# A change to a kernel

A Trainium2 kernel in Tile for eight cores. Each change is traced through the code before it is run; then its result is given, and at the end why.

## The inputs

From the reference program:

~~~python
kernel_name = 'mk_flamingo_gated_d1_seqx_r8_244991'
~~~

The reference program's inputs, by name, type and shape, before any split over the cores:

~~~text
x: bfloat16 [2, 512, 128]
ctx_768: bfloat16 [2, 154, 96]
g_xattn: bfloat16 [1]
g_ffn: bfloat16 [1]
L0_xattn_Wq: bfloat16 [128, 128]
L0_xattn_bq: bfloat16 [128]
L0_xattn_Wk: bfloat16 [96, 128]
L0_xattn_bk: bfloat16 [128]
L0_xattn_Wv: bfloat16 [96, 128]
L0_xattn_bv: bfloat16 [128]
L0_xattn_Wo: bfloat16 [128, 128]
L0_xattn_bo: bfloat16 [128]
L0_ffn_gate_w: bfloat16 [128, 8]
L0_ffn_w1: bfloat16 [8, 128, 512]
L0_ffn_b1: bfloat16 [8, 512]
L0_ffn_w2: bfloat16 [8, 512, 128]
L0_ffn_b2: bfloat16 [8, 128]
~~~

## The kernel

This version passes the check below.

~~~python
from concourse import mybir
BF = mybir.dt.bfloat16
F16 = mybir.dt.float16
F32 = mybir.dt.float32
AF = mybir.ActivationFunctionType
OP = mybir.AluOpType
AX = mybir.AxisListType
ET = mybir.EngineType
def input_shard_spec():
    return {
        "x": ("core_a", ("core_b", "hbm"), None),
        "ctx_768": ("core_a", None, None),
    }
def kernel(tc, ins, outs):
    nc = tc.nc
    out = outs[0]
    pe, dve, act, pool, sp = nc.tensor, nc.vector, nc.scalar, nc.gpsimd, nc.sync
    with tc.sbuf_pool(name="sb", bufs=1) as sb, tc.psum_pool(name="ps", bufs=1) as ps:
        def S(shape, dt, name):
            return sb.tile(shape, dt, name=name)
        def P(shape, dt, name, bank):
            return ps.tile(shape, dt, name=name, offset=bank * 2048)
        ident = S([128, 128], BF, "ident")
        onesb = S([128, 128], BF, "onesb")
        cmat = S([128, 128], BF, "cmat")
        x_s = S([128, 128], BF, "x_s")
        c_s = S([77, 192], BF, "c_s")
        wk = S([97, 128], BF, "wk")
        wv = S([97, 128], BF, "wv")
        wq = S([128, 128], BF, "wq")
        wo = S([128, 128], BF, "wo")
        bq = S([128, 1], BF, "bq")
        bqf = S([128, 1], F32, "bqf")
        bo = S([128, 1], BF, "bo")
        gw = S([128, 8], BF, "gw")
        g2 = S([128, 2], BF, "g2")
        w1 = S([128, 8, 512], BF, "w1")
        w2 = S([128, 8, 4, 128], BF, "w2")
        b1z = S([128, 512], BF, "b1z")
        b2z = S([128, 128], BF, "b2z")
        eps = S([128, 1], F32, "eps")
        cT = S([97, 256], BF, "cT")
        Vm = S([128, 4, 160], F16, "Vm")
        Vr = S([128, 544], F16, "Vr")
        OM = S([128, 160], F16, "OM")
        OR = S([128, 544], F16, "OR")
        ohP = S([128, 4, 32], F16, "ohP")
        mask = S([128, 4], F32, "mask")
        w1_d = ins["L0_ffn_w1"].rearrange("e d h -> d e h")
        w2_d = ins["L0_ffn_w2"].rearrange("e (p c) d -> p e (c d)", c=4)
        Km = [S([128, 128], F16, f"Km{j}") for j in range(4)]
        Pm = [S([128, 4, 128], BF, f"Pm{j}") for j in range(5)]
        sc = float(8 ** -0.5)
        M = S([128, 264], F16, "M")
        KmR = S([128, 4, 32], F16, "KmR")
        with tc.manual_schedule(engines={ET.PE, ET.Activation, ET.DVE, ET.Pool, ET.SP}):
            act.preload_act_table_set("natural_log_exp_and_others")
            dve.memset(onesb[:], 1.0)
            sp.dma_start(out=x_s[:], in_=ins["x"][0, :, :])
            sp.dma_start(out=wq[:], in_=ins["L0_xattn_Wq"][:, :])
            sp.dma_start(out=c_s[:], in_=ins["ctx_768"][0, :, :].rearrange("(p t) d -> p (t d)", t=2))
            sp.dma_start(out=wk[0:96, :], in_=ins["L0_xattn_Wk"][:, :])
            sp.dma_start(out=bq[:], in_=ins["L0_xattn_bq"][:].unsqueeze(1))
            sp.dma_start(out=wv[0:96, :], in_=ins["L0_xattn_Wv"][:, :])
            sp.dma_start(out=g2[:, 0:1], in_=ins["g_xattn"][:].unsqueeze(0).to_broadcast([128, 1]))
            sp.dma_start(out=g2[:, 1:2], in_=ins["g_ffn"][:].unsqueeze(0).to_broadcast([128, 1]))
            sp.dma_start(out=wo[:], in_=ins["L0_xattn_Wo"][:, :])
            pool.affine_select(ident[:], onesb[:], pattern=[[-1, 128]], compare_op=OP.is_equal, fill=0.0, base=0, channel_multiplier=1)
            pool.dma_start(out=wk[96:97, :], in_=ins["L0_xattn_bk"][:].unsqueeze(0))
            pool.dma_start(out=wv[96:97, :], in_=ins["L0_xattn_bv"][:].unsqueeze(0))
            pool.memset(b1z[:], -1e30)
            pool.dma_start(out=gw[:], in_=ins["L0_ffn_gate_w"][:, :])
            pool.dma_start(out=bo[:], in_=ins["L0_xattn_bo"][:].unsqueeze(1))
            for g in range(4):
                (sp, pool)[g % 2].dma_start(out=b1z[34 * g : 34 * g + 2, :], in_=ins["L0_ffn_b1"][2 * g : 2 * g + 2, :])
            pool.dma_start(out=b2z[0:8, :], in_=ins["L0_ffn_b2"][:, :])
            pool.memset(OR[:], 0.0)
            for g in range(4):
                pool.memset(OR[32 * g : 32 * g + 26, :].rearrange("p (c f) -> p c f", f=136)[:, :, 32 * g : 32 * g + 8], 1.0)
            pool.memset(ohP[:], 0.0)
            for i in range(4):
                e = slice(2 * i, 2 * i + 2)
                sp.dma_start(out=w1[:, e, :], in_=w1_d[:, e, :])
                sp.dma_start(out=w2[:, e, :, :].rearrange("p e c d -> p e (c d)"), in_=w2_d[:, e, :])
            dve.memset(eps[:], 1e-5)
            dve.memset(cT[:], 0.0)
            dve.memset(cT[96:97, 0:128], 1.0)
            dve.memset(cT[96:97, 128:256].rearrange("p (g k) -> p g k", g=4)[:, :, 0:26], 1.0)
            dve.memset(Vm[:], 0.0)
            dve.memset(OM[:], 0.0)
            dve.memset(OM[:].rearrange("p (j f) -> p j f", f=40)[:, :, 0:8], 1.0)
            dve.memset(Vr[:], 0.0)
            dve.tensor_reduce(mask[:], ident[:].rearrange("p (q j d) -> p j q d", q=4, j=4), AX.XY, OP.add)
            act.activation(cmat[:], ident[:], AF.Copy, bias=-1.0 / 128)
            act.activation(M[:, 0:128], ident[:], AF.Copy, bias=-1.0 / 128)
            act.activation(M[:, 136:264], ident[:], AF.Copy)
            def dummy(k, t):
                for _ in range(k):
                    pe.matmul(t, lhsT=onesb[:], rhs=onesb[:])
            p_R = P([128, 4, 128], F32, "p_R", 4)
            p_d = p_R[:, 0, :]
            dummy(14, p_d)
            p_xT = P([128, 128], BF, "p_xT", 0)
            pe.transpose(p_xT[:], x_s[:], ident[:])
            st1 = S([128, 6], F32, "st1")
            ag1 = S([128, 2], F32, "ag1")
            dve.bn_stats(st1[:], x_s[:])
            dve.bn_aggr(ag1[:], st1[:])
            xT = S([128, 128], BF, "xT")
            dummy(2, p_d)
            act.activation(xT[:], p_xT[:], AF.Copy)
            p_cs = P([128, 128], F32, "p_cs", 3)
            pe.matmul(p_cs[:], lhsT=onesb[:], rhs=wq[:])
            ln1 = S([128, 1], F32, "ln1")
            rs1 = S([128, 1], F32, "rs1")
            act.activation(ln1[:], ag1[:, 1:2], AF.Ln, bias=eps[:])
            ncs = S([128, 128], F32, "ncs")
            act.activation(ncs[:], p_cs[:], AF.Copy, scale=-1.0)
            act.activation(rs1[:], ln1[:], AF.Exp, scale=-0.5)
            p_XW = P([128, 128], F32, "p_XW", 2)
            dummy(1, p_d)
            pe.matmul(p_XW[:], lhsT=xT[:], rhs=wq[:])
            p_cT = P([96, 160], BF, "p_cT", 1)
            pe.transpose(p_cT[:, 0:77], c_s[:, 0:96], ident[0:77, 0:77])
            pe.transpose(p_cT[:, 80:157], c_s[:, 96:192], ident[0:77, 0:77])
            XW = S([128, 128], F16, "XW")
            dve.scalar_tensor_tensor(XW[:], ncs[:], ag1[:, 0:1], p_XW[:], OP.mult, OP.add)
            dg1 = S([128, 128], F16, "dg1")
            dve.tensor_scalar(dg1[:], ident[:], rs1[:], None, OP.mult)
            cTv = p_cT[:].rearrange("p (t k) -> p t k", t=2)
            act.activation(cT[0:96, 0:128].rearrange("p (t k) -> p t k", t=2), cTv[:, :, 0:64], AF.Copy)
            act.activation(
                cT[0:96, 128:256].rearrange("p (g k) -> p g k", g=4)[:, :, 0:26].rearrange("p g (t k) -> p g t k", t=2),
                cTv[:, :, 64:77].unsqueeze(1).to_broadcast([96, 4, 2, 13]),
                AF.Copy,
            )
            p_Q = P([128, 128], F32, "p_Q", 5)
            p_K = P([128, 160], F32, "p_K", 7)
            dummy(5, p_d)
            pe.matmul(p_K[:, 0:128], lhsT=wk[:], rhs=cT[:, 0:128], skip_group_check=True)
            pe.matmul(p_Q[:], lhsT=XW[:], rhs=dg1[:])
            pe.matmul(p_K[:, 128:160], lhsT=wk[:], rhs=cT[:, 128:160], skip_group_check=True)
            act.activation(bqf[:], bq[:], AF.Copy)
            QT = S([128, 128], F16, "QT")
            act.activation(QT[:], p_Q[:], AF.Identity, bias=bqf[:])
            for j in range(2):
                dve.tensor_scalar(Km[j][:], p_K[:, 0:128], mask[:, j : j + 1], None, OP.mult)
            p_V = P([128, 256], F32, "p_V", 6)
            dummy(2, p_d)
            pe.matmul(p_V[:, 0:128], lhsT=cT[:, 0:128], rhs=wv[:])
            pe.matmul(p_V[:, 128:256], lhsT=cT[:, 128:256], rhs=wv[:])
            p_S = P([128, 4, 512], F32, "p_S", 0)
            def scores(j0):
                for j in (j0, j0 + 1):
                    for q in range(4):
                        s = slice(32 * q, 32 * q + 32)
                        pe.matmul(p_S[:, q, 128 * j : 128 * j + 128], lhsT=Km[j][s, 0:128], rhs=QT[s, :])
            p_O = P([128, 128], F32, "p_O", 5)
            p_Z = P([128, 128], F32, "p_Z", 6)
            def exp(j):
                if j < 4:
                    act.activation(Pm[j][:], p_S[:, :, 128 * j : 128 * j + 128], AF.Exp, scale=sc)
                else:
                    act.activation(Pm[4][:], p_R[:], AF.Exp, scale=sc)
            def values(j):
                if j < 4:
                    kw = dict(start=j == 0, stop=j == 3, skip_group_check=True)
                    for q in range(4):
                        s = slice(32 * q, 32 * q + 32)
                        pe.matmul(p_Z[s, :], lhsT=OM[:, 32 * j : 32 * j + 32], rhs=Pm[j][:, q, :], **kw)
                    for q in range(4):
                        s = slice(32 * q, 32 * q + 32)
                        pe.matmul(p_O[s, :], lhsT=Vm[:, q, 32 * j : 32 * j + 32], rhs=Pm[j][:, q, :], **kw)
                else:
                    kw = dict(start=False, stop=False, skip_group_check=True)
                    for c in range(4):
                        pe.matmul(p_Z[:], lhsT=OR[:, 128 * c : 128 * c + 128], rhs=Pm[4][:, c, :], **kw)
                        pe.matmul(p_O[:], lhsT=Vr[:, 128 * c : 128 * c + 128], rhs=Pm[4][:, c, :], **kw)
            ga = S([128, 2], F32, "ga")
            gsn = S([128, 2], F32, "gsn")
            gt = S([128, 2], F32, "gt")
            ge = S([128, 2], F32, "ge")
            gd = S([128, 2], F32, "gd")
            gr = S([128, 2], F32, "gr")
            gn = S([128, 2], F32, "gn")
            woT = S([128, 128], BF, "woT")
            WoM = S([128, 264], F16, "WoM")
            boM = S([1, 264], F16, "boM")
            dummy(2, p_d)
            scores(0)
            exp(0)
            dve.tensor_copy(
                Vm[:].rearrange("p q (j f) -> p q j f", f=40)[:, :, :, 0:8],
                p_V[:, 0:128].rearrange("p (q j d) -> p q j d", q=4, j=4),
            )
            dve.scalar_tensor_tensor(
                KmR[:],
                p_K[:, 128:160].unsqueeze(1).to_broadcast([128, 4, 32]),
                1.0,
                mask[:].unsqueeze(2).to_broadcast([128, 4, 32]),
                OP.mult,
                OP.mult,
            )
            for j in range(2, 4):
                dve.tensor_scalar(Km[j][:], p_K[:, 0:128], mask[:, j : j + 1], None, OP.mult)
            for c in range(4):
                for g in range(4):
                    s = slice(32 * g, 32 * g + 32)
                    pe.matmul(p_R[s, c, :], lhsT=KmR[s, c, :], rhs=QT[s, :], tile_position=(32 * g, 32 * g))
            exp(1)
            for g in range(4):
                s = slice(32 * g, 32 * g + 32)
                o = Vr[s, :].rearrange("p (c f) -> p c f", f=136)[:, :, 32 * g : 32 * g + 8]
                i = p_V[s, 128 + 32 * g : 160 + 32 * g].rearrange("p (c d) -> p c d", c=4)
                dve.tensor_copy(o, i)
            p_oT = P([128, 128], BF, "p_oT", 7)
            pe.transpose(p_oT[:], wo[:], ident[:])
            dve.tensor_copy(woT[:], p_oT[:])
            dve.scalar_tensor_tensor(ga[:], g2[:], -1.0, g2[:], OP.mult, OP.max)
            dve.tensor_scalar(gsn[:], g2[:], 0.0, 2.0, OP.is_ge, OP.mult)
            values(0)
            p_g = P([128, 8], F32, "p_g", 7)
            pe.matmul(p_g[:], lhsT=cmat[:], rhs=gw[:])
            dve.tensor_scalar(M[:, 128:136], p_g[:], 0.5, None, OP.mult)
            exp(4)
            act.activation(ge[:], ga[:], AF.Exp, scale=-2.0)
            scores(2)
            values(1)
            exp(2)
            dve.tensor_scalar(gd[:], ge[:], 1.0, None, OP.add)
            dve.tensor_scalar(gn[:], ge[:], -1.0, 1.0, OP.mult, OP.add)
            dve.reciprocal(gr[:], gd[:])
            dve.scalar_tensor_tensor(gn[:], gsn[:], -1.0, gn[:], OP.add, OP.mult)
            dve.tensor_tensor(gt[:], gn[:], gr[:], OP.mult)
            p_wm = P([128, 264], F32, "p_wm", 7)
            pe.matmul(p_wm[:], lhsT=woT[:], rhs=M[:])
            dve.tensor_scalar(WoM[:], p_wm[:], gt[:, 0:1], None, OP.mult)
            p_bo = P([1, 264], F32, "p_bo", 4)
            pe.matmul(p_bo[:], lhsT=bo[:], rhs=M[:])
            dve.tensor_scalar(boM[:], p_bo[:], gt[0:1, 0:1], None, OP.mult)
            values(4)
            exp(3)
            values(2)
            p_h = [P([128, 4, 128], F32, f"p_h{i}", i) for i in range(4)]
            p_d = p_h[3][:, 0, :]
            values(3)
            lnZ = S([128, 128], F32, "lnZ")
            rZ = S([128, 128], F32, "rZ")
            oT = S([128, 128], F16, "oT")
            act.activation(lnZ[:], p_Z[:], AF.Ln)
            act.activation(rZ[:], lnZ[:], AF.Exp, scale=-1.0)
            dve.tensor_tensor(oT[:], p_O[:], rZ[:], OP.mult)
            p_C = P([128, 128], F32, "p_C", 7)
            p_X = P([128, 136], F32, "p_X", 4)
            for t, c in ((p_C, slice(0, 128)), (p_X, slice(128, 264))):
                pe.matmul(t[:], lhsT=xT[:], rhs=M[:, c], start=True, stop=False)
                pe.matmul(t[:], lhsT=onesb[0:1, :], rhs=boM[:, c], start=False, stop=False)
            dummy(6, p_d)
            for t, c in ((p_C, slice(0, 128)), (p_X, slice(128, 264))):
                pe.matmul(t[:], lhsT=oT[:], rhs=WoM[:, c], start=False, stop=True)
            dummy(16, p_d)
            sq = S([128, 128], F32, "sq")
            ssq = S([128, 1], F32, "ssq")
            ln2 = S([128, 1], F32, "ln2")
            rs2 = S([128, 1], F32, "rs2")
            act.activation(sq[:], p_C[:], AF.Square, accum_out=ssq[:])
            act.activation(ln2[:], ssq[:], AF.Ln, scale=1.0 / 128, bias=eps[:])
            x1 = S([128, 128], F16, "x1")
            act.activation(x1[:], p_C[:], AF.Copy)
            act.activation(rs2[:], ln2[:], AF.Exp, scale=-0.5)
            act.preload_act_table_set("gelu_and_others")
            mx = S([128, 1], F32, "mx")
            oh = S([128, 8], F32, "oh")
            mA = S([128, 2], F32, "mA")
            dve.tensor_reduce(mx[:], p_X[:, 0:8], AX.X, OP.max)
            dve.tensor_scalar(oh[:], p_X[:, 0:8], mx[:], None, OP.is_equal)
            dve.tensor_reduce(mA[:], oh[:].rearrange("p (i t) -> p t i", t=2), AX.X, OP.max)
            dve.tensor_copy(ohP[:, :, 0:8], oh[:].unsqueeze(1).to_broadcast([128, 4, 8]))
            p_oh = P([128, 128], F32, "p_oh", 7)
            pe.matmul(p_oh[:], lhsT=ohP[:].rearrange("p g e -> p (g e)"), rhs=ident[:])
            dg2 = [S([128, 128], F16, f"dg2{t}") for t in range(2)]
            xnT = [S([128, 128], F16, f"xnT{t}") for t in range(2)]
            for t in range(2):
                dve.tensor_scalar(dg2[t][:], ident[:], rs2[:], mA[:, t : t + 1], OP.mult, OP.mult)
            p_n = [P([128, 128], F32, f"p_n{t}", (5, 6)[t]) for t in range(2)]
            for t in range(2):
                pe.matmul(p_n[t][:], lhsT=x1[:], rhs=dg2[t][:])
            ohT = S([128, 128], F16, "ohT")
            dve.tensor_copy(ohT[:], p_oh[:])
            for t in range(2):
                dve.tensor_copy(xnT[t][:], p_n[t][:])
            b1v = b1z[:].rearrange("p (m c) -> p m c", c=4)
            for c in range(4):
                for i in range(4):
                    s = slice(32 * i, 32 * i + 8)
                    pe.matmul(p_h[i][:, c, :], lhsT=b1v[s, :, c], rhs=ohT[s, :], start=c == 0, stop=False, skip_group_check=True)
            hx = S([128, 1], F32, "hx")
            dve.scalar_tensor_tensor(hx[:], mx[:], -1.0, rs2[:], OP.mult, OP.mult)
            th = S([128, 8], F32, "th")
            act.activation(th[:], p_X[:, 0:8], AF.Tanh, scale=rs2[:], bias=hx[:])
            td = S([128, 8], F32, "td")
            tr = S([128, 8], F32, "tr")
            te = S([128, 8], F32, "te")
            ts = S([128, 1], F32, "ts")
            tw = S([128, 1], F32, "tw")
            sg = S([128, 1], F32, "sg")
            gAB = S([128, 2], F32, "gAB")
            x1r = S([128, 128], F32, "x1r")
            dve.tensor_copy(x1r[:], p_X[:, 8:136])
            dve.tensor_scalar(td[:], th[:], -1.0, 1.0, OP.mult, OP.add)
            dve.reciprocal(tr[:], td[:])
            dve.scalar_tensor_tensor(te[:], th[:], 1.0, tr[:], OP.add, OP.mult)
            dve.tensor_reduce(ts[:], te[:], AX.X, OP.add)
            dve.reciprocal(tw[:], ts[:])
            dve.tensor_tensor(sg[:], tw[:], gt[:, 1:2], OP.mult)
            dve.tensor_scalar(gAB[:], mA[:], sg[:], None, OP.mult)
            p_B = P([128, 128], F32, "p_B", 7)
            base = S([128, 128], F32, "base")
            h = []
            for i in range(4):
                for t in range(2):
                    w1v = w1[:, 2 * i + t, :].rearrange("p (m c) -> p m c", c=4)
                    for c in range(4):
                        pe.matmul(p_h[i][:, c, :], lhsT=w1v[:, :, c], rhs=xnT[t][:], start=False, stop=t == 1 and c == 3, skip_group_check=True)
                hi = S([128, 4, 128], BF, f"h{i}")
                act.activation(hi[:], p_h[i][:], AF.Gelu)
                h.append(hi)
            pe.matmul(p_B[:], lhsT=ohT[0:8, :], rhs=b2z[0:8, :])
            dve.scalar_tensor_tensor(base[:], p_B[:], sg[:], x1r[:], OP.mult, OP.add)
            p_Y = [P([128, 128], F32, f"p_Y{t}", (5, 6)[t]) for t in range(2)]
            for i, t in ((0, 0), (0, 1), (1, 0), (1, 1), (2, 0), (3, 0), (2, 1), (3, 1)):
                for c in range(4):
                    pe.matmul(p_Y[t][:], lhsT=h[i][:, c, :], rhs=w2[:, 2 * i + t, c, :], start=i == 0 and c == 0, stop=i == 3 and c == 3)
            accA = S([128, 128], F32, "accA")
            acc = S([128, 128], BF, "mine")
            dve.scalar_tensor_tensor(accA[:], p_Y[0][:], gAB[:, 0:1], base[:], OP.mult, OP.add)
            dve.scalar_tensor_tensor(acc[:], p_Y[1][:], gAB[:, 1:2], accA[:], OP.mult, OP.add)
        every = S([128, 1024], BF, "every")
        with tc.collective(replica_groups=[list(range(8))], shared_outs=[every[:]], sems=1) as cc:
            (recv,) = cc.sems
            cc.remote_dma_broadcast_einops(every[:], acc[:], remote_sem=recv, repeat="R (p f) d -> S (R p) (f d)", sizes={"f": 8})
            cc.wait_inc(recv, 16, acquire=[every[:]])
        nc.sync.dma_start(out=out[:, :, :].flatten().rearrange("(p f) -> p f", p=128), in_=every[:])
~~~

## The check

Each version is built for the chip and then run in the instruction-level simulator with its race detector on. The run must end, and the outputs must be finite and agree with the reference within bounds. A version can fail by a data race, a semaphore race, a deadlock, NaN or inf, wrong values, a read of memory that it has not written, or a refusal by the build. The simulator fills memory that was never written with NaN and refuses most reads of bytes that still belong to an earlier tile. Tile gives a tile its slot at its first write; tiles of one tag take their slots in the order in which the code first writes them, while other ready work may be reordered; a deadlock over slots is found when the kernel is built.

## Change 1, to the kernel above

~~~diff
--- before.py
+++ after.py
@@ -29,8 +29,8 @@
         wv = S([97, 128], BF, "wv")
         wq = S([128, 128], BF, "wq")
         wo = S([128, 128], BF, "wo")
-        bq = S([128, 1], BF, "bq")
-        bqf = S([128, 1], F32, "bqf")
+        bq = S([1, 128], BF, "bq")
+        tie = S([1, 8], BF, "tie")
         bo = S([128, 1], BF, "bo")
         gw = S([128, 8], BF, "gw")
         g2 = S([128, 2], BF, "g2")
@@ -41,11 +41,13 @@
         eps = S([128, 1], F32, "eps")
         cT = S([97, 256], BF, "cT")
         Vm = S([128, 4, 160], F16, "Vm")
-        Vr = S([128, 544], F16, "Vr")
+        Vr = S([128, 4, 32], F16, "Vr")
         OM = S([128, 160], F16, "OM")
-        OR = S([128, 544], F16, "OR")
+        OR = S([128, 32], F16, "OR")
         ohP = S([128, 4, 32], F16, "ohP")
         mask = S([128, 4], F32, "mask")
+        mr = S([128, 4], F32, "mr")
+        mrd = S([128, 32], F32, "mrd")
         w1_d = ins["L0_ffn_w1"].rearrange("e d h -> d e h")
         w2_d = ins["L0_ffn_w2"].rearrange("e (p c) d -> p e (c d)", c=4)
         Km = [S([128, 128], F16, f"Km{j}") for j in range(4)]
@@ -60,7 +62,7 @@
             sp.dma_start(out=wq[:], in_=ins["L0_xattn_Wq"][:, :])
             sp.dma_start(out=c_s[:], in_=ins["ctx_768"][0, :, :].rearrange("(p t) d -> p (t d)", t=2))
             sp.dma_start(out=wk[0:96, :], in_=ins["L0_xattn_Wk"][:, :])
-            sp.dma_start(out=bq[:], in_=ins["L0_xattn_bq"][:].unsqueeze(1))
+            sp.dma_start(out=bq[:], in_=ins["L0_xattn_bq"][:].unsqueeze(0))
             sp.dma_start(out=wv[0:96, :], in_=ins["L0_xattn_Wv"][:, :])
             sp.dma_start(out=g2[:, 0:1], in_=ins["g_xattn"][:].unsqueeze(0).to_broadcast([128, 1]))
             sp.dma_start(out=g2[:, 1:2], in_=ins["g_ffn"][:].unsqueeze(0).to_broadcast([128, 1]))
@@ -73,10 +75,13 @@
             pool.dma_start(out=bo[:], in_=ins["L0_xattn_bo"][:].unsqueeze(1))
             for g in range(4):
                 (sp, pool)[g % 2].dma_start(out=b1z[34 * g : 34 * g + 2, :], in_=ins["L0_ffn_b1"][2 * g : 2 * g + 2, :])
-            pool.dma_start(out=b2z[0:8, :], in_=ins["L0_ffn_b2"][:, :])
             pool.memset(OR[:], 0.0)
             for g in range(4):
-                pool.memset(OR[32 * g : 32 * g + 26, :].rearrange("p (c f) -> p c f", f=136)[:, :, 32 * g : 32 * g + 8], 1.0)
+                pool.memset(OR[32 * g : 32 * g + 26, 8 * g : 8 * g + 8], 1.0)
+            for e in range(8):
+                pool.memset(tie[:, e : e + 1], -e * 2.0**-24)
+            pool.memset(b2z[:], 0.0)
+            pool.dma_start(out=b2z[0:8, :], in_=ins["L0_ffn_b2"][:, :])
             pool.memset(ohP[:], 0.0)
             for i in range(4):
                 e = slice(2 * i, 2 * i + 2)
@@ -89,8 +94,9 @@
             dve.memset(Vm[:], 0.0)
             dve.memset(OM[:], 0.0)
             dve.memset(OM[:].rearrange("p (j f) -> p j f", f=40)[:, :, 0:8], 1.0)
-            dve.memset(Vr[:], 0.0)
             dve.tensor_reduce(mask[:], ident[:].rearrange("p (q j d) -> p j q d", q=4, j=4), AX.XY, OP.add)
+            dve.tensor_reduce(mr[:], ident[:].rearrange("p (r k) -> p r k", r=4), AX.X, OP.add)
+            dve.tensor_copy(mrd[:].rearrange("p (r d) -> p r d", r=4), mr[:].unsqueeze(2).to_broadcast([128, 4, 8]))
             act.activation(cmat[:], ident[:], AF.Copy, bias=-1.0 / 128)
             act.activation(M[:, 0:128], ident[:], AF.Copy, bias=-1.0 / 128)
             act.activation(M[:, 136:264], ident[:], AF.Copy)
@@ -107,15 +113,15 @@
             dve.bn_stats(st1[:], x_s[:])
             dve.bn_aggr(ag1[:], st1[:])
             xT = S([128, 128], BF, "xT")
-            dummy(2, p_d)
             act.activation(xT[:], p_xT[:], AF.Copy)
             p_cs = P([128, 128], F32, "p_cs", 3)
+            dummy(1, p_d)
             pe.matmul(p_cs[:], lhsT=onesb[:], rhs=wq[:])
             ln1 = S([128, 1], F32, "ln1")
             rs1 = S([128, 1], F32, "rs1")
             act.activation(ln1[:], ag1[:, 1:2], AF.Ln, bias=eps[:])
-            ncs = S([128, 128], F32, "ncs")
-            act.activation(ncs[:], p_cs[:], AF.Copy, scale=-1.0)
+            csm = S([128, 128], F32, "csm")
+            dve.tensor_tensor(csm[:], p_cs[:], ag1[:, 0:1].to_broadcast([128, 128]), OP.mult)
             act.activation(rs1[:], ln1[:], AF.Exp, scale=-0.5)
             p_XW = P([128, 128], F32, "p_XW", 2)
             dummy(1, p_d)
@@ -124,7 +130,7 @@
             pe.transpose(p_cT[:, 0:77], c_s[:, 0:96], ident[0:77, 0:77])
             pe.transpose(p_cT[:, 80:157], c_s[:, 96:192], ident[0:77, 0:77])
             XW = S([128, 128], F16, "XW")
-            dve.scalar_tensor_tensor(XW[:], ncs[:], ag1[:, 0:1], p_XW[:], OP.mult, OP.add)
+            dve.tensor_tensor(XW[:], p_XW[:], csm[:], OP.subtract)
             dg1 = S([128, 128], F16, "dg1")
             dve.tensor_scalar(dg1[:], ident[:], rs1[:], None, OP.mult)
             cTv = p_cT[:].rearrange("p (t k) -> p t k", t=2)
@@ -135,20 +141,21 @@
                 AF.Copy,
             )
             p_Q = P([128, 128], F32, "p_Q", 5)
-            p_K = P([128, 160], F32, "p_K", 7)
-            dummy(5, p_d)
-            pe.matmul(p_K[:, 0:128], lhsT=wk[:], rhs=cT[:, 0:128], skip_group_check=True)
-            pe.matmul(p_Q[:], lhsT=XW[:], rhs=dg1[:])
-            pe.matmul(p_K[:, 128:160], lhsT=wk[:], rhs=cT[:, 128:160], skip_group_check=True)
-            act.activation(bqf[:], bq[:], AF.Copy)
+            p_K = P([128, 128], F32, "p_K", 7)
+            p_V = P([128, 288], F32, "p_V", 6)
+            pe.matmul(p_Q[:], lhsT=bq[:], rhs=onesb[0:1, :], start=True, stop=False)
+            dummy(4, p_d)
+            pe.matmul(p_K[:], lhsT=wk[:], rhs=cT[:, 0:128])
+            pe.matmul(p_Q[:], lhsT=XW[:], rhs=dg1[:], start=False, stop=True)
             QT = S([128, 128], F16, "QT")
-            act.activation(QT[:], p_Q[:], AF.Identity, bias=bqf[:])
-            for j in range(2):
-                dve.tensor_scalar(Km[j][:], p_K[:, 0:128], mask[:, j : j + 1], None, OP.mult)
-            p_V = P([128, 256], F32, "p_V", 6)
-            dummy(2, p_d)
-            pe.matmul(p_V[:, 0:128], lhsT=cT[:, 0:128], rhs=wv[:])
-            pe.matmul(p_V[:, 128:256], lhsT=cT[:, 128:256], rhs=wv[:])
+            act.activation(QT[:], p_Q[:], AF.Copy)
+            def keys(j):
+                dve.scalar_tensor_tensor(Km[j][:], p_K[:], 1.0, mask[:, j : j + 1].to_broadcast([128, 128]), OP.mult, OP.mult)
+            keys(0)
+            keys(1)
+            pe.matmul(p_V[:, 256:288], lhsT=wk[:], rhs=cT[:, 128:160], skip_group_check=True)
+            pe.matmul(p_V[:, 0:128], lhsT=cT[:, 0:128], rhs=wv[:], skip_group_check=True)
+            pe.matmul(p_V[:, 128:256], lhsT=cT[:, 128:256], rhs=wv[:], skip_group_check=True)
             p_S = P([128, 4, 512], F32, "p_S", 0)
             def scores(j0):
                 for j in (j0, j0 + 1):
@@ -174,8 +181,11 @@
                 else:
                     kw = dict(start=False, stop=False, skip_group_check=True)
                     for c in range(4):
-                        pe.matmul(p_Z[:], lhsT=OR[:, 128 * c : 128 * c + 128], rhs=Pm[4][:, c, :], **kw)
-                        pe.matmul(p_O[:], lhsT=Vr[:, 128 * c : 128 * c + 128], rhs=Pm[4][:, c, :], **kw)
+                        s = slice(32 * c, 32 * c + 32)
+                        pe.matmul(p_Z[s, :], lhsT=OR[:], rhs=Pm[4][:, c, :], **kw)
+                    for c in range(4):
+                        s = slice(32 * c, 32 * c + 32)
+                        pe.matmul(p_O[s, :], lhsT=Vr[:, c, :], rhs=Pm[4][:, c, :], **kw)
             ga = S([128, 2], F32, "ga")
             gsn = S([128, 2], F32, "gsn")
             gt = S([128, 2], F32, "gt")
@@ -186,61 +196,73 @@
             woT = S([128, 128], BF, "woT")
             WoM = S([128, 264], F16, "WoM")
             boM = S([1, 264], F16, "boM")
+            Mlo = S([128, 8], BF, "Mlo")
+            WoMlo = S([128, 8], BF, "WoMlo")
             dummy(2, p_d)
             scores(0)
             exp(0)
-            dve.tensor_copy(
-                Vm[:].rearrange("p q (j f) -> p q j f", f=40)[:, :, :, 0:8],
-                p_V[:, 0:128].rearrange("p (q j d) -> p q j d", q=4, j=4),
-            )
             dve.scalar_tensor_tensor(
                 KmR[:],
-                p_K[:, 128:160].unsqueeze(1).to_broadcast([128, 4, 32]),
+                p_V[:, 256:288].unsqueeze(1).to_broadcast([128, 4, 32]),
                 1.0,
                 mask[:].unsqueeze(2).to_broadcast([128, 4, 32]),
                 OP.mult,
                 OP.mult,
             )
-            for j in range(2, 4):
-                dve.tensor_scalar(Km[j][:], p_K[:, 0:128], mask[:, j : j + 1], None, OP.mult)
-            for c in range(4):
-                for g in range(4):
-                    s = slice(32 * g, 32 * g + 32)
-                    pe.matmul(p_R[s, c, :], lhsT=KmR[s, c, :], rhs=QT[s, :], tile_position=(32 * g, 32 * g))
+            keys(2)
+            keys(3)
+            dve.tensor_copy(
+                Vm[:].rearrange("p q (j f) -> p q j f", f=40)[:, :, :, 0:8],
+                p_V[:, 0:128].rearrange("p (q j d) -> p q j d", q=4, j=4),
+            )
+            dve.scalar_tensor_tensor(
+                Vr[:],
+                p_V[:, 128:256].rearrange("p (c f) -> p c f", c=4),
+                1.0,
+                mrd[:].unsqueeze(1).to_broadcast([128, 4, 32]),
+                OP.mult,
+                OP.mult,
+            )
+            for i in range(4):
+                for c in range(4):
+                    r = (c + i) % 4
+                    pe.matmul(
+                        p_R[32 * r : 32 * r + 32, c, :],
+                        lhsT=KmR[32 * c : 32 * c + 32, r, :],
+                        rhs=QT[32 * c : 32 * c + 32, :],
+                        tile_position=(32 * c, 32 * r),
+                    )
             exp(1)
-            for g in range(4):
-                s = slice(32 * g, 32 * g + 32)
-                o = Vr[s, :].rearrange("p (c f) -> p c f", f=136)[:, :, 32 * g : 32 * g + 8]
-                i = p_V[s, 128 + 32 * g : 160 + 32 * g].rearrange("p (c d) -> p c d", c=4)
-                dve.tensor_copy(o, i)
-            p_oT = P([128, 128], BF, "p_oT", 7)
-            pe.transpose(p_oT[:], wo[:], ident[:])
-            dve.tensor_copy(woT[:], p_oT[:])
+            p_oT = P([128, 136], F32, "p_oT", 7)
+            pe.matmul(p_oT[:, 0:128], lhsT=wo[:], rhs=ident[:], skip_group_check=True)
+            pe.matmul(p_oT[:, 128:136], lhsT=cmat[:], rhs=gw[:], skip_group_check=True)
+            values(0)
+            scores(2)
+            exp(4)
+            exp(2)
+            dve.tensor_copy(woT[:], p_oT[:, 0:128])
+            dve.tensor_scalar(M[:, 128:136], p_oT[:, 128:136], 0.5, None, OP.mult)
+            dve.scalar_tensor_tensor(Mlo[:], p_oT[:, 128:136], 0.5, M[:, 128:136], OP.mult, OP.subtract)
             dve.scalar_tensor_tensor(ga[:], g2[:], -1.0, g2[:], OP.mult, OP.max)
             dve.tensor_scalar(gsn[:], g2[:], 0.0, 2.0, OP.is_ge, OP.mult)
-            values(0)
-            p_g = P([128, 8], F32, "p_g", 7)
-            pe.matmul(p_g[:], lhsT=cmat[:], rhs=gw[:])
-            dve.tensor_scalar(M[:, 128:136], p_g[:], 0.5, None, OP.mult)
-            exp(4)
             act.activation(ge[:], ga[:], AF.Exp, scale=-2.0)
-            scores(2)
             values(1)
-            exp(2)
             dve.tensor_scalar(gd[:], ge[:], 1.0, None, OP.add)
             dve.tensor_scalar(gn[:], ge[:], -1.0, 1.0, OP.mult, OP.add)
             dve.reciprocal(gr[:], gd[:])
             dve.scalar_tensor_tensor(gn[:], gsn[:], -1.0, gn[:], OP.add, OP.mult)
             dve.tensor_tensor(gt[:], gn[:], gr[:], OP.mult)
+            values(4)
             p_wm = P([128, 264], F32, "p_wm", 7)
-            pe.matmul(p_wm[:], lhsT=woT[:], rhs=M[:])
+            pe.matmul(p_wm[:], lhsT=woT[:], rhs=M[:], start=True, stop=False, skip_group_check=True)
+            pe.matmul(p_wm[:, 128:136], lhsT=woT[:], rhs=Mlo[:], start=False, stop=True, skip_group_check=True)
             dve.tensor_scalar(WoM[:], p_wm[:], gt[:, 0:1], None, OP.mult)
+            dve.scalar_tensor_tensor(WoMlo[:], p_wm[:, 128:136], gt[:, 0:1], WoM[:, 128:136], OP.mult, OP.subtract)
+            exp(3)
+            values(2)
             p_bo = P([1, 264], F32, "p_bo", 4)
             pe.matmul(p_bo[:], lhsT=bo[:], rhs=M[:])
             dve.tensor_scalar(boM[:], p_bo[:], gt[0:1, 0:1], None, OP.mult)
-            values(4)
-            exp(3)
-            values(2)
             p_h = [P([128, 4, 128], F32, f"p_h{i}", i) for i in range(4)]
             p_d = p_h[3][:, 0, :]
             values(3)
@@ -252,52 +274,61 @@
             dve.tensor_tensor(oT[:], p_O[:], rZ[:], OP.mult)
             p_C = P([128, 128], F32, "p_C", 7)
             p_X = P([128, 136], F32, "p_X", 4)
+            p_CT = P([128, 128], F32, "p_CT", 0)
+            kw = dict(start=False, stop=False, skip_group_check=True)
             for t, c in ((p_C, slice(0, 128)), (p_X, slice(128, 264))):
-                pe.matmul(t[:], lhsT=xT[:], rhs=M[:, c], start=True, stop=False)
-                pe.matmul(t[:], lhsT=onesb[0:1, :], rhs=boM[:, c], start=False, stop=False)
-            dummy(6, p_d)
-            for t, c in ((p_C, slice(0, 128)), (p_X, slice(128, 264))):
-                pe.matmul(t[:], lhsT=oT[:], rhs=WoM[:, c], start=False, stop=True)
-            dummy(16, p_d)
+                pe.matmul(t[:], lhsT=xT[:], rhs=M[:, c], start=True, stop=False, skip_group_check=True)
+                pe.matmul(t[:], lhsT=onesb[0:1, :], rhs=boM[:, c], **kw)
+            pe.matmul(p_X[:, 0:8], lhsT=xT[:], rhs=Mlo[:], **kw)
+            pe.matmul(p_X[:, 0:8], lhsT=onesb[0:1, :], rhs=tie[:], **kw)
+            pe.matmul(p_CT[:], lhsT=M[:, 0:128], rhs=xT[:], start=True, stop=False)
+            pe.matmul(p_CT[:], lhsT=boM[:, 0:128], rhs=onesb[0:1, :], start=False, stop=False)
+            dummy(4, p_d)
+            pe.matmul(p_C[:], lhsT=oT[:], rhs=WoM[:, 0:128], start=False, stop=True, skip_group_check=True)
+            pe.matmul(p_X[:], lhsT=oT[:], rhs=WoM[:, 128:264], **kw)
+            pe.matmul(p_X[:, 0:8], lhsT=oT[:], rhs=WoMlo[:], start=False, stop=True, skip_group_check=True)
+            pe.matmul(p_CT[:], lhsT=WoM[:, 0:128], rhs=oT[:], start=False, stop=True)
+            dummy(12, p_d)
             sq = S([128, 128], F32, "sq")
             ssq = S([128, 1], F32, "ssq")
             ln2 = S([128, 1], F32, "ln2")
             rs2 = S([128, 1], F32, "rs2")
+            rsAB = S([128, 2], F16, "rsAB")
+            biasAB = S([128, 2], F32, "biasAB")
+            mx = S([128, 1], F32, "mx")
+            mx2 = S([128, 2], F32, "mx2")
+            mA = S([128, 2], F32, "mA")
+            x1T = S([128, 128], F16, "x1T")
+            ohT = S([128, 128], F16, "ohT")
+            xnT = [S([128, 128], F16, f"xnT{t}") for t in range(2)]
             act.activation(sq[:], p_C[:], AF.Square, accum_out=ssq[:])
+            dve.tensor_reduce(mx[:], p_X[:, 0:8], AX.X, OP.max)
+            dve.tensor_reduce(mx2[:], p_X[:, 0:8].rearrange("p (i t) -> p t i", t=2), AX.X, OP.max)
+            dve.tensor_tensor(
+                ohP[:, :, 0:8],
+                p_X[:, 0:8].unsqueeze(1).to_broadcast([128, 4, 8]),
+                mx[:].unsqueeze(2).to_broadcast([128, 4, 8]),
+                OP.is_equal,
+            )
+            dve.tensor_scalar(biasAB[:], mx2[:], mx[:], 1e30, OP.subtract, OP.mult)
+            p_oh = P([128, 128], F32, "p_oh", 6)
+            pe.matmul(p_oh[:], lhsT=ohP[:].rearrange("p g e -> p (g e)"), rhs=ident[:])
+            dve.tensor_copy(ohT[:], p_oh[:])
             act.activation(ln2[:], ssq[:], AF.Ln, scale=1.0 / 128, bias=eps[:])
-            x1 = S([128, 128], F16, "x1")
-            act.activation(x1[:], p_C[:], AF.Copy)
-            act.activation(rs2[:], ln2[:], AF.Exp, scale=-0.5)
+            act.activation(x1T[:], p_CT[:], AF.Copy)
+            for t in range(2):
+                act.activation(rsAB[:, t : t + 1], ln2[:], AF.Exp, scale=-0.5, bias=biasAB[:, t : t + 1])
             act.preload_act_table_set("gelu_and_others")
-            mx = S([128, 1], F32, "mx")
-            oh = S([128, 8], F32, "oh")
-            mA = S([128, 2], F32, "mA")
-            dve.tensor_reduce(mx[:], p_X[:, 0:8], AX.X, OP.max)
-            dve.tensor_scalar(oh[:], p_X[:, 0:8], mx[:], None, OP.is_equal)
-            dve.tensor_reduce(mA[:], oh[:].rearrange("p (i t) -> p t i", t=2), AX.X, OP.max)
-            dve.tensor_copy(ohP[:, :, 0:8], oh[:].unsqueeze(1).to_broadcast([128, 4, 8]))
-            p_oh = P([128, 128], F32, "p_oh", 7)
-            pe.matmul(p_oh[:], lhsT=ohP[:].rearrange("p g e -> p (g e)"), rhs=ident[:])
-            dg2 = [S([128, 128], F16, f"dg2{t}") for t in range(2)]
-            xnT = [S([128, 128], F16, f"xnT{t}") for t in range(2)]
+            p_n = [P([128, 128], F32, f"p_n{t}", (5, 7)[t]) for t in range(2)]
             for t in range(2):
-                dve.tensor_scalar(dg2[t][:], ident[:], rs2[:], mA[:, t : t + 1], OP.mult, OP.mult)
-            p_n = [P([128, 128], F32, f"p_n{t}", (5, 6)[t]) for t in range(2)]
+                pe.matmul(p_n[t][:], lhsT=rsAB[:, t : t + 1].to_broadcast([128, 128]), rhs=ident[:])
             for t in range(2):
-                pe.matmul(p_n[t][:], lhsT=x1[:], rhs=dg2[t][:])
-            ohT = S([128, 128], F16, "ohT")
-            dve.tensor_copy(ohT[:], p_oh[:])
-            for t in range(2):
-                dve.tensor_copy(xnT[t][:], p_n[t][:])
+                dve.tensor_tensor(xnT[t][:], p_n[t][:], x1T[:], OP.mult)
             b1v = b1z[:].rearrange("p (m c) -> p m c", c=4)
             for c in range(4):
                 for i in range(4):
                     s = slice(32 * i, 32 * i + 8)
                     pe.matmul(p_h[i][:, c, :], lhsT=b1v[s, :, c], rhs=ohT[s, :], start=c == 0, stop=False, skip_group_check=True)
-            hx = S([128, 1], F32, "hx")
-            dve.scalar_tensor_tensor(hx[:], mx[:], -1.0, rs2[:], OP.mult, OP.mult)
-            th = S([128, 8], F32, "th")
-            act.activation(th[:], p_X[:, 0:8], AF.Tanh, scale=rs2[:], bias=hx[:])
             td = S([128, 8], F32, "td")
             tr = S([128, 8], F32, "tr")
             te = S([128, 8], F32, "te")
@@ -307,13 +338,20 @@
             gAB = S([128, 2], F32, "gAB")
             x1r = S([128, 128], F32, "x1r")
             dve.tensor_copy(x1r[:], p_X[:, 8:136])
-            dve.tensor_scalar(td[:], th[:], -1.0, 1.0, OP.mult, OP.add)
-            dve.reciprocal(tr[:], td[:])
-            dve.scalar_tensor_tensor(te[:], th[:], 1.0, tr[:], OP.add, OP.mult)
-            dve.tensor_reduce(ts[:], te[:], AX.X, OP.add)
-            dve.reciprocal(tw[:], ts[:])
-            dve.tensor_tensor(sg[:], tw[:], gt[:, 1:2], OP.mult)
-            dve.tensor_scalar(gAB[:], mA[:], sg[:], None, OP.mult)
+            hx = S([128, 1], F32, "hx")
+            th = S([128, 8], F32, "th")
+            dve.tensor_tensor(rs2[:], rsAB[:, 0:1], rsAB[:, 1:2], OP.add)
+            dve.tensor_tensor(mA[:], mx2[:], mx[:].to_broadcast([128, 2]), OP.is_equal)
+            dve.scalar_tensor_tensor(hx[:], mx[:], -1.0, rs2[:], OP.mult, OP.mult)
+            def router():
+                act.activation(th[:], p_X[:, 0:8], AF.Tanh, scale=rs2[:], bias=hx[:])
+                dve.tensor_scalar(td[:], th[:], -1.0, 1.0, OP.mult, OP.add)
+                dve.reciprocal(tr[:], td[:])
+                dve.scalar_tensor_tensor(te[:], th[:], 1.0, tr[:], OP.add, OP.mult)
+                dve.tensor_reduce(ts[:], te[:], AX.X, OP.add)
+                dve.reciprocal(tw[:], ts[:])
+                dve.tensor_tensor(sg[:], tw[:], gt[:, 1:2], OP.mult)
+                dve.tensor_scalar(gAB[:], mA[:], sg[:], None, OP.mult)
             p_B = P([128, 128], F32, "p_B", 7)
             base = S([128, 128], F32, "base")
             h = []
@@ -325,7 +363,9 @@
                 hi = S([128, 4, 128], BF, f"h{i}")
                 act.activation(hi[:], p_h[i][:], AF.Gelu)
                 h.append(hi)
-            pe.matmul(p_B[:], lhsT=ohT[0:8, :], rhs=b2z[0:8, :])
+                if i == 0:
+                    router()
+            pe.matmul(p_B[:], lhsT=ohT[:], rhs=b2z[:])
             dve.scalar_tensor_tensor(base[:], p_B[:], sg[:], x1r[:], OP.mult, OP.add)
             p_Y = [P([128, 128], F32, f"p_Y{t}", (5, 6)[t]) for t in range(2)]
             for i, t in ((0, 0), (0, 1), (1, 0), (1, 1), (2, 0), (3, 0), (2, 1), (3, 1)):
~~~

### Trace

1. The diff in order.
- `bq` becomes [1,128]; `bqf` goes; `tie` [1,8], `mr`, `mrd` are new; `Vr` becomes [128,4,32] and `OR` [128,32].
- Pool: `OR` ones, eight `tie` memsets, and a `b2z` memset before its DMA. DVE: `mr`, `mrd` replace the `Vr` memset.
- LayerNorm 1: `csm` replaces `ncs`; `XW` is a subtraction.
- `p_K` shrinks to 128 columns (bank 7), `p_V` grows to 288 (bank 6), and `p_Q` (bank 5) takes the bias by matmul.
- Remainder scores: `p_R` (bank 4) is indexed by head differently, with `tile_position=(32 * c, 32 * r)`; `values(4)` works per quadrant.
- `p_oT` (bank 7) is F32 with 136 columns; `Mlo`, `WoMlo` are residuals; `scores(2)`, `exp(4)`, `exp(2)`, `p_bo` move.
- `p_CT` is new in bank 0; `p_oh` goes to bank 6, `p_n` to banks 5 and 7; `rsAB`, `biasAB`, `mx2`, `x1T` are new; the router becomes a function called after the first Gelu.

2. Projections. `pe.matmul(p_Q[:], lhsT=bq[:], rhs=onesb[0:1, :], start=True, stop=False)` gives bq[m] at every token. The later `start=False` product adds to it. Between them come only dummies (bank 4) and `p_K` (bank 7), so no other start clears bank 5's bits. `csm` is column sum times mean, and `XW` is `p_XW` minus it: the same value as before, with one PSUM input per DVE instruction.

3. `p_V` takes three start matmuls at columns 256:288, 0:128 and 128:256, 1152 bytes in one bank. The Trainium skill's PSUM page says a first matmul clears bits but not data; none of the three accumulates, so all three ranges survive.

4. Remainder heads by hand. `mask` column j selects p = 32q+8j+d. For i=0, c=0: r=0, head (0,0). For i=1, c=3: r=0, `KmR[96:128, 0, :]`, head (3,0), output `p_R[0:32, 3, :]`. For i=3, c=3: r=2, head (3,2). So the partition group is j and the free index is q. All 16 pairs are covered once.
In `values(4)`, `OR` has ones at rows 32g..32g+25, columns 8g..8g+7, so `p_Z[s, :]` row 8j+d sums head (c,j). `mr[p, r]` is 1 exactly when p//32 is r, and `mrd` repeats it over d, so `Vr[:, c, :]` keeps V dims 32c+8r+d on key group r. Sums and values agree. `Vr` is written in full, so its lost memset is not needed. Padding keys 26..31 have zero columns in `cT`, ones row included, hence zero V and no count in `OR`.

5. Can those `p_R` matmuls collide? Each quadrant r now receives row tiles c = r, r-1, r-2, r-3, where the old code kept one row tile per quadrant. The tensor engine page and the PSUM page of the Trainium skill warn that different row tiles writing one bank and quadrant at once collide. Order here: (0,0),(1,1),(2,2),(3,3),(0,1),(1,2)... Quadrant 1 sees issue 1 and issue 4; quadrant 0 sees issue 0 and issue 7. Repeats are three or seven issues apart, at disjoint columns c. Matmuls complete in program order, but four-way overlap of 128-column streams is possible on silicon with ~4 ns starts. Nothing explicit separates issues 1 and 4. All are on one engine queue writing disjoint bytes, so no byte is raced. This stays a residual risk. The tile positions equal the operands' start partitions, so they are legal.

6. Bank handovers. `values(0)` writes bank 6 after `KmR`, `Vm` and `Vr`, all printed earlier, have read `p_V`. `p_oT` takes bank 7 after `keys(2)`, `keys(3)` read `p_K`. `p_wm` follows `woT`, `M`, `Mlo`. `p_bo` in bank 4 follows `exp(4)`. `p_oh` in bank 6 follows `lnZ`; `p_n` in 5 and 7 follows `oT` and the Square of `p_C`; `p_Y[1]` in 6 follows the `ohT` copy; `p_B` in 7 follows `xnT[1]`.

7. `p_CT` shares bank 0 with `p_h[0]`, whose tile() call comes earlier. Does that place the wrong owner? A slot goes to a tile at first write: `p_CT` is written first, `x1T` reads it, then `b1v` writes `p_h[0]`. Dummies touch only `p_h[3]` in bank 3. Ownership is consistent.

8. Queue cycles. ACT runs exp(0), exp(1), exp(4), exp(2), ge, exp(3). PE runs scores(0), `p_R`, `p_oT`, values(0), scores(2), values(1), values(4), `p_wm`, values(2). exp(2) needs scores(2), which needs only keys(2), keys(3) and earlier reads. `gd` on DVE waits for `ge`, behind exp(2); PE reaches scores(2) without `gd`. `p_wm` needs `Mlo`, ahead of `gd` on DVE. No cycle forms.

9. Accumulation in `p_X`: one start over 136 columns, then partial adds on 0:8 with start False. Bits are set there, so they add. Columns 8:136 never get a stop, but the stop flag has no hardware effect and `skip_group_check=True` is on these calls. `p_wm` is alike.

10. Routing. `biasAB` is (mx2 - mx)·1e30: exactly 0 for the winning parity, otherwise hugely negative but finite (a gap of 5 gives -5e30). Exp gives rs or 0, so `rsAB` is finite in F16 and its sum `rs2` is rs. The broadcast weight gives `p_n[t]` equal to rs per token, and `xnT` is that times `x1T`, shaped [d, token]. `tie` shifts expert e by -e·2^-24, which bf16 holds exactly. It is written before use.

11. `p_B` now contracts 128 rows. `ohT` repeats the one-hot at rows 32g, but `pool.memset(b2z[:], 0.0)` makes rows 8..127 zero, and the following DMA fills rows 0..7 after it by Tile's tracked overlap. `ohP` columns beyond 8 per group are zeroed.

12. `router()` sits after the first Gelu; `sg` and `gAB` are written before `base` and `accA`. Tanh runs under the same table set as before.

13. Forecast. No certain fault was found. The riskiest new access is the `p_R` block with row tiles rotating through quadrants; what favours it is `r = (c + i) % 4`, which keeps adjacent issues apart, and disjoint columns on one in-order engine. The values agree, so the version should pass; a bank conflict is the main alternative.

Verdict before the run: it passes the check (chance of passing: 72 in 100).

### Result

The version failed with a data race.

~~~text
concourse.bass_interp.WorkerRaceCondition: Worker process crashed during simulation: 1 (exit code 1), 2 (exit code 1), 3 (exit code 1), 4 (exit code 1), 5 (exit code 1), 6 (exit code 1), 7 (exit code 1), 8 (exit code 1)
Worker 1 raised bass_rust.PsumBankConflict: PSUM bank conflict (core 0): PE WRITE(p_R_199) and the earlier PE WRITE(p_R_199) both use PSUM bank 4, partitions 32-63, and nothing orders them: the earlier instruction is PE instruction #86 and engine PE is only synchronized with PE instructions through #62. PSUM collision: two Tensor Engine matmuls from different row tiles (stationary operands at SBUF partitions 32 and 0, tiling mode 32x32) write the same PSUM bank quadrant (partitions 32-63 and 32-63) without ordering. The PE array runs different row tiles of one tiling mode concurrently; on trn2 [cut]
Prior Instruction I-292 :  PE Matmult out=[dt.float32@p_R_199_set+16512:[[512, 32], [1, 128]]] in=[dt.float16@QT_253_set+4096:[[128, 32], [1, 128]], dt.float16@KmR_138_set+4128:[[128, 32], [1, 32]]] start_tensor_calc=True stop_tensor_calc=True tile_size=(32, 32) tile_position=(32, 32) ldweights=False  layer=timed_kernel
Current Instruction I-295 :  PE Matmult out=[dt.float32@p_R_199_set+16384:[[512, 32], [1, 128]]] in=[dt.float16@QT_253_set:[[128, 32], [1, 128]], dt.float16@KmR_138_set+32:[[128, 32], [1, 32]]] start_tensor_calc=True stop_tensor_calc=True tile_size=(32, 32) tile_position=(0, 32) ldweights=False  layer=timed_kernel
Prior Instruction Traceback:
File "kernel.py", line 229, in kernel
pe.matmul(
Current Instruction Traceback:
File "kernel.py", line 229, in kernel
pe.matmul(
(
~~~

## Trying a fix

Step 5 named this risk. The message's instruction #86, row tile 0, and the earlier write from row tile 32 both hit bank 4, partitions 32-63: its issues 4 and 1. Each row tile c needs its own bank; `p_S[:, c, 0:128]` is free after `exp(0)`.

~~~diff
--- before.py
+++ after.py
@@ -169,5 +169,5 @@
                     act.activation(Pm[j][:], p_S[:, :, 128 * j : 128 * j + 128], AF.Exp, scale=sc)
                 else:
-                    act.activation(Pm[4][:], p_R[:], AF.Exp, scale=sc)
+                    act.activation(Pm[4][:], p_S[:, :, 0:128], AF.Exp, scale=sc)
             def values(j):
                 if j < 4:
@@ -228,5 +228,5 @@
                     r = (c + i) % 4
                     pe.matmul(
-                        p_R[32 * r : 32 * r + 32, c, :],
+                        p_S[32 * r : 32 * r + 32, c, 0:128],
                         lhsT=KmR[32 * c : 32 * c + 32, r, :],
                         rhs=QT[32 * c : 32 * c + 32, :],
~~~

Bank c of `p_S` is written by row tile c alone, in `scores` and in the remainder, so the collision goes. The writes wait for `exp(0)`, which needs only `scores(0)`, so no cycle forms; `scores(2)` uses columns 256:512. `p_R` keeps only dummy products. No PSUM is added. The remaining risk is a second fault further on, such as the stepless broadcast weight `rsAB`, or a value outside its bounds. Chance of passing: 80 in 100.

The patched version passed the check.

The run confirms the whole version, though not on a chip. The patch cures the fault: each bank of `p_S` takes one row tile, and heads and rotation stay. It gives up the overlap of the remainder scores with `exp(0)`, and of `scores(2)` with `exp(4)`, which now share banks. In the cause, "instruction #86, row tile 0" is false: the message says "the earlier instruction is PE instruction #86", the write from row tile 32.

## Why change 1 failed

The Trainium skill's PSUM page gives the deciding rule: different row tiles may not write one bank and quadrant at once, and software must order them. Queue order is not enough. Before the change, `tile_position=(32 * g, 32 * g)` tied each quadrant to one row tile.

A chip is exposed too: the page measured error 1004 at four or more columns, here 128. Whether this spacing overlaps on silicon was not run.

The trace in hindsight. Step 5 had the exact pair and the right rule, then kept it only as a residual risk: "All are on one engine queue writing disjoint bytes, so no byte is raced." It assumed that a race needs shared bytes. It also let a spacing of three issues stand for order, though the two issues between write other quadrants and order nothing; its own ~4 ns starts argued for overlap. The printed `tile_position=(32 * c, 32 * r)` against the removed `(32 * g, 32 * g)` showed the loss before any run.

Step 13 then counted "disjoint columns on one in-order engine" in favour, repeating the error, and wrote "No certain fault was found".

Step 5 also cites too widely: the collision warning stands on the PSUM page, while the tensor engine page tells a row-and-column packing to use one PSUM bank per row tile. That layout is what the patched version adopts. Step 4's head mapping holds, and the patched version keeps it.

To carry over. When a change alters `tile_position` or the operand slices of small matmuls, list the row tiles that write each PSUM bank and quadrant: two different ones of one tiling mode with nothing ordering them is a conflict, whatever their columns and whatever the queue order.
